# A change to a kernel

A Trainium2 kernel in raw Bass. Each change is traced through the code before it is run; then its result is given, and at the end why.

## The inputs

The reference program's inputs, by name, type and shape:

~~~text
x: float32 [8, 100, 512]
ctx_1024: float32 [8, 722, 512]
mask_BxS2_bk0: bool [8, 722]
g_xattn: float32 [2]
g_ffn: float32 [2]
L0_xattn_ln_x_g: float32 [512]
L0_xattn_ln_x_b: float32 [512]
L0_xattn_ln_l_g: float32 [512]
L0_xattn_ln_l_b: float32 [512]
L0_xattn_Wq: float32 [512, 1024]
L0_xattn_Wkv: float32 [512, 2048]
L0_xattn_Wout: float32 [1024, 512]
L0_xattn_ln_o_g: float32 [512]
L0_xattn_ln_o_b: float32 [512]
L0_ffn_router_w: float32 [512, 4]
L0_ffn_router_b: float32 [4]
L0_ffn_w1: float32 [4, 512, 2048]
L0_ffn_w3: float32 [4, 512, 2048]
L0_ffn_w2: float32 [4, 2048, 512]
L1_xattn_Wq: float32 [512, 512]
L1_xattn_bq: float32 [512]
L1_xattn_Wk: float32 [512, 512]
L1_xattn_bk: float32 [512]
L1_xattn_Wv: float32 [512, 512]
L1_xattn_bv: float32 [512]
L1_xattn_Wo: float32 [512, 512]
L1_xattn_bo: float32 [512]
L1_ffn_Wg: float32 [8, 512]
L1_ffn_W1: float32 [8, 1024, 512]
L1_ffn_W2: float32 [8, 1024, 512]
L1_ffn_W3: float32 [8, 512, 1024]
~~~

## The kernel

This version passes the check below. Parts that the changes do not touch are left out, as marked.

~~~python
import concourse.bass as bass
from concourse import mybir
from contextlib import ExitStack, contextmanager
F32 = mybir.dt.float32
F32R = mybir.dt.float32r
U8 = mybir.dt.uint8
ALU = mybir.AluOpType
ACT = mybir.ActivationFunctionType
AX = mybir.AxisListType
class Chain:
    def __init__(self, eng, sem):
        self.eng, self.sem, self.base, self.n = eng, sem, 1, 0
# ... lines 13 to 24 left out
class RoutingAhead:
    def __init__(self, nc, name, ctx, x_shape, router_t, bias, logits):
        B, M, D = x_shape
        P = 128
        KD, E = D // P, router_t.shape[1]
        self.router_t, self.bias, self.experts = router_t, bias, E
        self.loads = 1 if bias is None else 2
        self.loaded, self.stored = (nc.alloc_semaphore(f"{name}_ahead_{n}") for n in ("loaded", "stored"))
        self.logits = logits[:, 0:B * E].rearrange("p (b e) -> p b e", e=E)
        self.r_t = ctx.enter_context(nc.sbuf_tensor(f"{name}_ahead_r_t", [P, KD, E], F32))
        if bias is not None:
            self.r_bias = ctx.enter_context(nc.sbuf_tensor(f"{name}_ahead_r_bias", [P, E], F32))
        self.xn_dram = nc.dram_tensor(f"{name}_xn", [B * M, D], F32, kind="Internal").ap()
    def load(self, eng):
        E = self.experts
        eng.dma_start(self.r_t[:, :, :], self.router_t.rearrange("(k p) e -> p k e", p=128), allow_slow_non_contiguous=True).then_inc(self.loaded, 16)
        if self.bias is not None:
            eng.dma_start(self.r_bias[:, :], self.bias.rearrange("(a e) -> a e", a=1).to_broadcast([128, E])).then_inc(self.loaded, 16)
def perceiver_attention(nc, ctx_rows, x_in, keep_mask, ln_x_g, ln_x_b, ln_l_g, ln_l_b, wq, wkv, wout,
                        ln_o_g, ln_o_b, gate, x_out, ahead):
    B, M, D = x_in.shape
    N = ctx_rows.shape[1]
    P = 128
    HD = 64
# ... lines 49 to 51 left out
    KD = D // P
    KEYS = N + M
    CT = (N + P - 1) // P
# ... lines 55 to 57 left out
    KT = (KEYS + P - 1) // P
    END = KT - 1
# ... lines 60 to 64 left out
    BANK = 512
# ... lines 66 to 72 left out
    QP = PAIRS // 2
    HM = HB * M
    with ExitStack() as ctx:
        def sb(name, shape, dt=F32, where=ctx):
            return where.enter_context(nc.sbuf_tensor("a_" + name, shape, dt))
        def ps(name, shape):
            return ctx.enter_context(nc.psum_tensor("a_" + name, shape, F32))
        def sem(name):
            return nc.alloc_semaphore("a_" + name)
# ... lines 82 to 89 left out
        rows = sb("rows", [P, CT, D])
# ... lines 91 to 108 left out
        probs_t = sb("probs_t", [P, 2, KT * M])
# ... lines 110 to 197 left out
        y_ready = sem("y_ready")
# ... lines 199 to 245 left out
        for part in range(2):
# ... lines 247 to 275 left out
        def wait_read(eng, *keys):
            for bank in range(2):
                uses = [kv_use[key] for key in keys if kv_use[key] % 2 == bank]
                if uses:
                    eng.wait_ge(kv_free[bank], max(uses) // 2 + 1)
# ... lines 281 to 286 left out
        def _(sp):
            def load_rows(b):
                full = P * (CT - 1)
                sp.dma_start(rows[:, 0:CT - 1, :], ctx_rows[b, 0:full, :].rearrange("(t p) d -> p t d", p=P)).then_inc(rows_loaded, 16)
                sp.dma_start(rows[0:CROWS[-1], CT - 1, :], ctx_rows[b, full:N, :]).then_inc(rows_loaded, 16)
# ... lines 292 to 300 left out
            def load_weights(n):
                k, half = n % KD, n // KD
                sp.dma_start(stage[k], wkv[P * k:P * k + P, INNER * half:INNER * half + INNER]).then_inc(w_loaded[n], 16)
# ... lines 304 to 306 left out
            def store_normal(b):
                sp.wait_ge(xn_done, b + 1)
                sp.dma_start(ahead.xn_dram[M * b:M * b + M, :], normal_of(b)).then_inc(ahead.stored, 16)
            for h in range(2):
                sp.dma_start(lat[0:M, HB * h:HB * h + HB, :], x_in[HB * h:HB * h + HB].rearrange("b p d -> p b d")).then_inc(l_loaded[h], 16)
# ... lines 312 to 324 left out
            sp.dma_start(res[0:M, :], x_in[0, :, :]).then_inc(res_loaded, 16)
# ... lines 326 to 348 left out
            for b in range(B):
# ... lines 350 to 355 left out
                sp.dma_start(v_sb[0:HD, :, END, :], vt_dram[b // 2 * 2:b // 2 * 2 + 2, first:first + HD, :].rearrange("u p d -> p u d")).then_inc(vt_loaded, 16)
# ... lines 357 to 361 left out
                if b:
                    sp.wait_ge(x_done, b)
                    sp.dma_start(x_out[b - 1, :, :], tail[0:M, :]).then_inc(x_stored, 16)
                    sp.dma_start(res[0:M, :], x_in[b, :, :]).then_inc(res_loaded, 16)
# ... lines 366 to 376 left out
            sp.wait_ge(ahead.stored, 16 * B)
        @block.gpsimd
        def _(pool):
            pool.sem_inc(pool_chain, 1)
# ... lines 381 to 410 left out
        def _(act):
# ... lines 412 to 417 left out
            def prepare(p, t):
# ... lines 419 to 423 left out
                nc.scalar.activation(kvin_hi[p % 2][:, :, c:c + n], src, ACT.Copy).then_inc(in_hi_done, 1)
# ... lines 425 to 431 left out
            def values(i, v):
                half, t = divmod(v, END)
# ... lines 434 to 439 left out
                nc.scalar.activation(v_sb[0:n, half, t, :], kv_bank("v", i, v)[0:n, 0:HALF], ACT.Copy).then_inc(kv_sem("v", i, v), 1)
            def tail_values(u):
                act.wait_ge(v_ready, u + 1)
                nc.scalar.activation(wout_sb[:, u, :], kv_bank("tail", u), ACT.Copy).then_inc(kv_sem("tail", u), 1)
            def keys(n, part):
                c, w = PART[part]
                act.wait_ge(k_ready, 2 * n + part + 1)
                if n:
                    act.wait_ge(s_ready, 2 * n)
                nc.scalar.activation(k_hi[:, c:c + w], kv_bank("k", n, part)[:, 0:w], ACT.Copy).then_inc(k_hi_done, 1)
            def move_t(n, x):
# ... lines 451 to 454 left out
                nc.scalar.activation(probs_t[:, x, M * a:M * b], t_ps[:, 0:M * (b - a)], ACT.Copy).then_inc(ta_done, 1)
            def move_next(b):
# ... lines 457 to 459 left out
                nc.scalar.activation(xn_t[:, :, :], turn_bank(b).rearrange("p (k q) -> p k q", q=P)[:, :, 0:M], ACT.Copy).then_inc(turn_sem(b), 1)
# ... lines 461 to 464 left out
            def weights(n):
# ... lines 466 to 468 left out
                nc.scalar.activation((wk_hi, wv_hi)[n // KD][:, n % KD, :], stage[n % KD], ACT.Copy).then_inc(w_hi_done, 1)
            def high_latents(h):
                for k in range(KD):
                    act.wait_ge(lat_t_done, KD * h + k + 1)
                    nc.scalar.activation(lt_hi[:, k, HM * h:HM * h + HM], lat_t[:, k, HM * h:HM * h + HM], ACT.Copy).then_inc(lt_hi_done, 1)
# ... lines 474 to 531 left out
        def _(pe):
# ... lines 533 to 557 left out
            def values(i, v):
                half, t = divmod(v, END)
# ... lines 560 to 571 left out
            def tail_values(u):
                pair, half = divmod(u, 2)
# ... lines 574 to 579 left out
            def keys(n, part, ks):
# ... lines 581 to 583 left out
                if ks[0] == 0:
                    if hp == 0:
                        wait_read(pe, *(("in", i, t) for t in range(NEED[part])))
                        if part:
                            pe.wait_ge(lt_loaded, 32 * (i + 1) + 32 * ((i + 1) // 2))
                    wait_kv("k", n, part)
# ... lines 590 to 619 left out
            def attend(n):
                i, hp = divmod(n, PAIRS)
                half = hp // QP
                pe.wait_ge(ta_done, 2 * n + 2)
                pe.wait_ge(tb_done, 2 * n + 2)
                if hp % QP == 0:
                    wait_read(pe, *(("v", i, END * half + t) for t in range(END)))
# ... lines 627 to 634 left out
            def finish(i):
# ... lines 636 to 640 left out
                ins.then_inc(y_ready, 1)
# ... lines 642 to 650 left out
            def route_next(b):
                if b == 0:
                    pe.wait_ge(ahead.loaded, 16 * ahead.loads)
# ... lines 654 to 664 left out
            def finish_last(*ks):
# ... lines 666 to 670 left out
                if ks[-1] == PAIRS - 1:
                    ins.then_inc(y_ready, 1)
# ... lines 673 to 743 left out
        def _(dve):
            dve.sem_inc(chain, 1)
# ... lines 746 to 783 left out
            def keys(n, part):
                c, w = PART[part]
                dve.wait_ge(k_hi_done, 2 * n + part + 1)
                nc.vector.tensor_tensor(k_lo[:, c:c + w], kv_bank("k", n, part)[:, 0:w], k_hi[:, c:c + w].bitcast(F32),
                                        ALU.subtract).then_inc(kv_sem("k", n, part), 1)
# ... lines 789 to 798 left out
            def move_t(n, x):
# ... lines 800 to 803 left out
                nc.vector.tensor_copy(probs_t[:, x, M * a:M * b], t_ps[:, 0:M * (b - a)]).then_inc(tb_done, 1)
            def move_o(n):
                i, hp = divmod(n, PAIRS)
                dve.wait_ge(o_ready, n + 1)
                if i:
                    dve.wait_ge(y_ready, i)
                nc.vector.tensor_copy(out_t[:, hp, :], o_ps[:, 0:M]).then_inc(o_free, 1)
            def project(i):
                dve.wait_ge(y_ready, i + 1)
                if i:
                    dve.wait_ge(xt_ready, i)
                    dve.wait_ge(ahead.stored, 16 * i)
# ... lines 816 to 823 left out
            def finish(i):
                y = y_bank(i) if i == B - 1 else tail
                own.link(nc.vector.scalar_tensor_tensor(tail[0:M, :], y[0:M, :], mean_var[0:M, OUT, 0:1], gain_o[0:M, :], ALU.subtract, ALU.mult))
                if i == B - 1:
                    dve.sem_inc(kv_sem("y", i), 1)
# ... lines 829 to 841 left out
            def keep_logits(b):
                dve.wait_ge(routed, b + 1)
                if b == 0:
                    dve.wait_ge(ahead.loaded, 16 * ahead.loads)
                nc.vector.tensor_tensor(ahead.logits[0:M, b, :], route_bank(b)[0:M, 0:ahead.experts], ahead.r_bias[0:M, :], ALU.add).then_inc(route_sem(b), 1)
            def weights(n):
# ... lines 848 to 965 left out
TOP = 2
# ... lines 967 to 971 left out
PARTS = (slice(0, 96), slice(96, 100))
class ExpertTensors:
    def __init__(self, nc, name, ctx, B, tokens, D, E, core, last):
        P = 128
        KD, FG = D // P, HIDDEN // E
        def sb(n, shape, dt=F32, where=ctx):
            return where.enter_context(nc.sbuf_tensor(f"{name}_{n}", shape, dt))
        self.wab_hi = sb("wab_hi", [P, E, KD, 2 * FG], F32R)
        with ExitStack() as early:
            self.wab_raw = sb("wab_raw", [P, E, KD, 2 * FG], where=early)
        self.wab_lo = sb("wab_lo", [P, E, KD, 2 * FG], F32R)
        with ExitStack() as front:
            self.scratch = sb("scratch", [P, 5200], where=front)
            self.at_row = sb("at_row", [P, B * TOP, P], F32R, where=front)
            self.in_slot = sb("in_slot", [P, B * TOP, 2, slots(tokens, E)], F32R, where=front)
        self.y_got = self.x_res = None
        if last:
            with ExitStack() as back:
                self.y_got = sb("y_got", [P, B, TOP, D], where=back)
                self.x_res = sb("x_res", [P, B, D], where=back)
        self.x_hi = sb("x_hi", [P, core, KD, P], F32R)
        self.x_lo = sb("x_lo", [P, core, KD, P], F32R)
def gated_experts(nc, name, x_in, routing, pieces, gate, gates, y_pairs, x_out, core, tensors=None, ahead=None, handed=None):
    B, M, D = x_in.shape
    P = 128
    T = B * M
    PAD = B // 2
    KD = D // P
    E = routing.experts
    FG = HIDDEN // E
    FC = FG // P
    G = pieces.shape[0]
# ... lines 1004 to 1006 left out
    SLOTS = slots(T, E)
    CORE, TAIL = core, SLOTS - core
    RING = 4
    BANK = 512
# ... lines 1011 to 1014 left out
    PAIR = 2
# ... lines 1016 to 1018 left out
    with ExitStack() as ctx:
        def sb(n, shape, dt=F32, where=ctx):
            return where.enter_context(nc.sbuf_tensor(f"{name}_{n}", shape, dt))
        def sem(n):
            return nc.alloc_semaphore(f"{name}_{n}")
        if tensors is None:
            tensors = ExpertTensors(nc, name, ctx, B, T, D, E, core, x_out is not None)
# ... lines 1026 to 1043 left out
        def cut(*dims):
# ... lines 1045 to 1052 left out
            return piece
        chosen = cut(B, E)
        sums = [cut(PAD + B, E) for _ in range(4)]
        pos = cut(B, E)
        above, equal = (cut(B, E, E) for _ in range(2))
        before, starts_of = (cut(E, E) for _ in range(2))
# ... lines 1059 to 1062 left out
        slot_at = cut(SLOTS + 1)
        token = cut(1)
        unused_at = cut(SLOTS)
        token_of = cut(B)
        pair_of = cut(B, TOP)
        reached = cut(B * TOP, SLOTS + 1)
        filled = cut(E, TILES)
        count, start, end = cut(E), cut(E), cut(E)
        passed = cut(SLOTS, E)
        expert_f = cut(SLOTS)
        banks = ctx.enter_context(nc.psum_tensor(f"{name}_banks", [P, 8, BANK], F32))
        H, HT_T, Y = 0, 2, 4
        POS, CONST = 0, 7
        EARLY = 6
# ... lines 1077 to 1083 stand in the diff
        const_done = sem("const_done")
        tanh_done = sem("tanh_done")
        iota_ready = sem("iota_ready")
        shift_done = sem("shift_done")
        exp_done = sem("exp_done")
        chosen_done = sem("chosen_done")
# ... lines 1090 to 1099 left out
        raw_loaded = [both(f"raw_loaded{n}") for n in range(RING)]
# ... lines 1101 to 1103 left out
        h_ready, s_done, h_done, t_ready = both("h_ready"), both("s_done"), both("h_done"), both("t_ready")
        hi_done, lo_done, y_ready, add_done = both("hi_done"), both("lo_done"), both("y_ready"), both("add_done")
        block = ctx.enter_context(nc.Block())
        H0, LO0, ADD0, LOW0 = 2, 2, 4, 1
        SIZE = (CORE, TAIL)
# ... lines 1109 to 1118 left out
        def wait_low(eng, q, g, c):
            eng.wait_ge((wlo_pool, wlo_dve)[by_dve(g, c)][q], LOW0 + low_count[g, c])
# ... lines 1121 to 1133 left out
        def wait_raw(eng, q, n):
            if q == 0 and n < DIRECT:
                eng.wait_ge(direct_loaded[n // 2], 16)
            elif in_place(n):
                g, c = divmod(n, PIECES)
                eng.wait_ge(place_loaded[(c - NEAR) // PAIR][q], 16 * g)
            else:
                turn, slot = divmod(ringed[q].index(n), RING)
                eng.wait_ge(raw_loaded[slot][q], 16 * (turn + 1))
# ... lines 1143 to 1156 left out
        def _(sp):
            for n in range(0, DIRECT, 2):
                sp.dma_start(y_acc[:, n:n + 2, :], pieces[0, n:n + 2, :, :].rearrange("c p d -> p c d")).then_inc(direct_loaded[n // 2], 16)
            def load(q, n):
                g, c = divmod(n, PIECES)
                if in_place(n):
                    if c == NEAR:
                        sp.wait_ge(h_ready[q], SIZE[q] * g)
                    if (c - NEAR) % PAIR == 0:
                        to = tensors.wab_raw[:, :, :, :].rearrange("p e k f -> p (e k f)")[:, BANK * c:BANK * (c + PAIR)].rearrange("p (c d) -> p c d", d=D)
                        sp.dma_start(to, pieces[g, c:c + PAIR, :, :].rearrange("c p d -> p c d")).then_inc(place_loaded[(c - NEAR) // PAIR][q], 16)
                    return
                slot = ringed[q].index(n)
                if slot >= RING:
                    wait_low(sp, q, *divmod(ringed[q][slot - RING], PIECES))
# ... lines 1172 to 1174 left out
                sp.dma_start(raw[:, slot % RING, :], pieces[g, c, :, :]).then_inc(raw_loaded[slot % RING][q], 16)
            sp.dma_start(tanh_g[:, :], gate.to_broadcast([P, 1])).then_inc(c_loaded, 16)
            def load_again():
                if x_out is not None:
                    sp.dma_start(x_res[0:M, :, :], x_in.rearrange("b p d -> p b d")).then_inc(x_again, 16)
            for n in range(DIRECT, G * PIECES):
                load(0, n)
            sp.wait_ge(expert_done, 2)
            used = sp.value_load(expert[0:1, SLOTS:SLOTS + 1], min_val=0, max_val=SLOTS)
            with sp.If(used > CORE):
                for n in range(G * PIECES):
# ... lines 1186 to 1198 stand in the diff
            rows = y_pairs[1:1 + TOP * T, :].rearrange("(b m k) d -> m b (k d)", m=M, k=TOP)
            for b in range(B):
                for p in PARTS:
                    sp.dma_start(of_tokens(y_got[p, b:b + 1, :, :]), rows[p, b:b + 1, :]).then_inc(y_loaded[b], 16)
            stores = 0
            for b in range(B):
# ... lines 1205 to 1210 left out
        def _(pool):
            for q in range(2):
                pool.sem_inc(wlo_pool[q], LOW0)
# ... lines 1214 to 1221 left out
            for n in range(4):
                nc.gpsimd.memset(sums[n][:, 0:PAD, :], 0.0).then_inc(const_done, 1)
# ... lines 1224 to 1235 left out
            def gather_rows(q):
                for s in range(SIZE[q]):
# ... lines 1238 to 1242 left out
                    if q == 0 and s + 1 == min(AHEAD, CORE):
                        pool.sem_inc(gathered, 1)
            def scatter_sums(q):
                for s in range(SIZE[q]):
                    n = FIRST[q] + s
                    pool.wait_ge(add_done[q], ADD0 + SIZE[q] * (G - 1) + s + 1)
                    nc.gpsimd.indirect_dma_start(y_pairs[:, :], bass.IndirectOffsetOnAxis(ap=rows_at[:, 1, n:n + 1], axis=0),
                                                 y_acc[:, s, :], None).then_inc(y_scattered, 16)
            pool.wait_ge(rows_done, 1)
            gather_rows(0)
            pool.wait_ge(expert_done, 2)
            used = pool.value_load(expert[0:1, SLOTS:SLOTS + 1], min_val=0, max_val=SLOTS)
            low_weights(0, 0, G * PIECES)
            scatter_sums(0)
            with pool.If(used > CORE):
                pool.wait_ge(y_scattered, 16 * CORE)
# ... lines 1259 to 1264 stand in the diff
                n = PIECES * g + c
                wait_raw(act, q, n)
                nc.scalar.activation(split_dst(wab_hi, wy_hi, c), raw_of(q, n), ACT.Copy).then_inc(whi_done[q], 1)
            def split_inner(q, g):
                act.wait_ge(h_ready[q], SIZE[q] * g)
                for c in range(LAST):
                    split(q, g, c)
            def move_tokens(q, s):
                act.wait_ge(st_ready[q], s + 1)
                nc.scalar.activation(x_hi[:, s, :, :], token_bank(s).rearrange("p (k q) -> p k q", q=P), ACT.Copy).then_inc(xhi_done[q], 1)
            def high_hidden(q, g, s):
                act.wait_ge(t_ready[q], SIZE[q] * g + s + 1)
                nc.scalar.activation(ht_hi[:, s, :, :], banks[:, HT_T + s % 2, 0:FG].rearrange("p (f t) -> p f t", t=P),
                                     ACT.Copy).then_inc(hi_done[q], 1)
            def group(q, g, turning):
                for s in range(SIZE[q]):
                    n = SIZE[q] * g + s
                    act.wait_ge(h_ready[q], n + 1)
                    if n >= 2:
                        act.wait_ge(t_ready[q], n - 1)
                    nc.scalar.activation(h_sb[:, s % 2, :], banks[:, H + s % 2, 0:FG], ACT.Silu).then_inc(s_done[q], 1)
# ... lines 1286 to 1289 left out
                    for c in last_pieces(q, g, s):
                        if g:
                            act.wait_ge(y_ready[q], SIZE[q] * g)
# ... lines 1293 to 1303 left out
            used = act.value_load(expert[0:1, SLOTS:SLOTS + 1], min_val=0, max_val=SLOTS)
            move_tokens(0, 0)
            move_tokens(0, 1)
            for g in range(G):
                group(0, g, g == 0)
                if g + 1 < G:
                    split_inner(0, g + 1)
            with act.If(used > CORE):
                act.wait_ge(add_done[0], ADD0 + CORE * G)
                for c in range(LAST):
                    split(1, 0, c)
                for s in range(TAIL):
                    move_tokens(1, s)
                for g in range(G):
# ... lines 1318 to 1325 stand in the diff
            nc.tensor.matmul(banks[:, CONST, 0:P], ones, earlier, start=True, stop=True)
            nc.tensor.matmul(banks[:, CONST, P:P + 1], earlier, ones[:, 0:1], start=True, stop=True).then_inc(iota_ready, 1)
            pe.wait_ge(chosen_done, 1)
            flat = "p b e -> p (b e)"
            nc.tensor.matmul(banks[:, POS, B * E:2 * B * E], ones[0:M, :], chosen[0:M, :, :].rearrange(flat), start=True, stop=True).then_inc(count_ready, 1)
            nc.tensor.matmul(banks[0:M, POS, 0:B * E], earlier[0:M, 0:M], chosen[0:M, :, :].rearrange(flat), start=True, stop=True).then_inc(count_ready, 1)
# ... lines 1332 to 1337 left out
            for i in range(B * TOP):
                if i % B == 0:
                    pe.wait_ge(at_row_done, i // B + 1)
                ins = nc.tensor.matmul(banks[:, CONST, 0:2 * SLOTS], at_row[0:M, i, :], in_slot[0:M, i, :, :].rearrange("p t s -> p (t s)"),
                                       start=(i == 0), stop=(i == B * TOP - 1))
            ins.then_inc(rows_ready, 1)
            slot_expert += [expert_of(s) for s in range(EARLY, CORE)]
# ... lines 1345 to 1352 left out
            def hidden(q, g, s, e):
# ... lines 1354 to 1357 left out
                ins.then_inc(h_ready[q], 1)
# ... lines 1359 to 1364 left out
            def project(q, g, s, e):
# ... lines 1366 to 1370 left out
                ins.then_inc(y_ready[q], 1)
            def first_group(q, turning, experts):
                size = SIZE[q]
# ... lines 1374 to 1391 left out
            def other_groups(q, experts):
                size = SIZE[q]
# ... lines 1394 to 1425 left out
            with pe.If(used > CORE):
                pe.wait_ge(add_done[0], ADD0 + CORE * G)
                for s in range(TAIL):
                    turn_tokens(1, s)
                pe.wait_ge(xlo_done[1], TAIL)
# ... lines 1431 to 1434 left out
        def _(dve):
            dve.sem_inc(chain, 1)
            for q in range(2):
                dve.sem_inc(h_done[q], H0)
                dve.sem_inc(lo_done[q], LO0)
                dve.sem_inc(add_done[q], ADD0)
                dve.sem_inc(wlo_dve[q], LOW0)
# ... lines 1442 to 1479 left out
            nc.vector.tensor_scalar(expert[:, 0:SLOTS], expert_f[0:1, :], float(E - 1), None, ALU.min).then_inc(expert_done, 1)
# ... lines 1481 to 1512 left out
            nc.vector.tensor_copy(rows_at[:, 0, :], banks[:, CONST, 0:SLOTS]).then_inc(rows_done, 1)
# ... lines 1514 to 1516 left out
            nc.vector.tensor_copy(expert[:, SLOTS:SLOTS + 1], end[0:1, E - 1:E]).then_inc(expert_done, 1)
# ... lines 1518 to 1525 left out
            def add(q, g, s):
                n = SIZE[q] * g + s
                dve.wait_ge(y_ready[q], n + 1)
                if g == 0:
                    nc.vector.tensor_copy(y_acc[:, s, :], banks[:, Y + s % 4, :]).then_inc(add_done[q], 1)
                else:
                    dve.wait_ge(add_done[q], ADD0 + n - SIZE[q] + 1)
                    nc.vector.tensor_tensor(y_acc[:, s, :], y_acc[:, s, :], banks[:, Y + s % 4, :], ALU.add).then_inc(add_done[q], 1)
            def group(q, g, turning):
                size = SIZE[q]
                for s in range(size):
                    n = size * g + s
                    dve.wait_ge(s_done[q], n + 1)
                    nc.vector.tensor_tensor(h_sb[:, s % 2, :], h_sb[:, s % 2, :], banks[:, H + s % 2, FG:2 * FG], ALU.mult).then_inc(h_done[q], 1)
# ... lines 1540 to 1569 left out
            used = dve.value_load(expert[0:1, SLOTS:SLOTS + 1], min_val=0, max_val=SLOTS)
            for g in range(G):
                group(0, g, g == 0)
            with dve.If(used > CORE):
                dve.wait_ge(add_done[0], ADD0 + CORE * G)
                for c in range(LAST):
                    split(1, 0, c)
                for s in range(TAIL):
                    low_tokens(1, s)
                for g in range(G):
                    group(1, g, False)
            if x_out is None:
# ... lines 1582 to 1587 left out
                                                         ALU.mult, ALU.add)
                    if k == 0:
                        own.link(ins)
                ins.then_inc(x_done, 1)
class ContextAhead:
    def __init__(self, nc, ctx, over, tokens, ctx_pieces, wk_t, wv_t):
# ... lines 1594 to 1642 stand in the diff
def strided_attention(nc, x_in, y_pairs, gates, ahead, sums, wq_t, bias_qkv, wo_t, bo, gate, x_out, routing):
    B, M, D = x_in.shape
    P = 128
    H = 16
    HD = D // H
    KD = D // P
    QH = P // HD
    HH = H // 2
    T = B * M
    HT = T // 2
    HB = B // 2
    BJ = ahead.width // QH
    J = BJ // B
    BANK = 512
    RING = sums.RING
    EPS = 1e-5
    SCALE = HD ** -0.5
    with ExitStack() as ctx:
        def sb(n, shape, dt=F32, where=ctx):
            return where.enter_context(nc.sbuf_tensor("g_" + n, shape, dt))
        def sem(n):
            return nc.alloc_semaphore("g_" + n)
        with ExitStack() as early:
            first_lo = sb("first_lo", [P, RING, TOP, D], F32R, where=early)
        sb("sums", [P, (RING * TOP + B) * D])
        y_got, x_mid, sums_of, x_loaded, y_loaded = sums.y_got, sums.x_mid, sums.of, sums.x_loaded, sums.y_loaded
        with ExitStack() as early:
            wo_raw, _, wq_raw = (sb(n, [P, KD, D], where=early) for n in ("wo_raw", "between", "wq_raw"))
        wo_lo, wo_hi = (sb(n, [P, KD, D], F32R) for n in ("wo_lo", "wo_hi"))
        wq_lo, wq_hi = (sb(n, [P, KD, D], F32R) for n in ("wq_lo", "wq_hi"))
        k_bd = sb("k_bd", [P, KD, B, QH * J])
        v_t = sb("v_t", [P, KD, BJ])
# ... lines 1675 to 1681 left out
        ident = sb("ident", [P, P])
        stats = sb("stats", [P, B, 6])
        mean_var = sb("mean_var", [P, B, 2])
        std = sb("std", [P, B])
        rstd = sb("rstd", [P, B])
        xn_hi, xn_lo = ahead.xn_hi, ahead.xn_lo
# ... lines 1688 to 1696 stand in the diff
        next_t = [room[b // fits][:, KD * M * (b % fits):KD * M * (b % fits + 1)].rearrange("p (k q) -> p k q", q=M) for b in range(B)]
        v_nat = y_got[:, :, :, :].rearrange("p u k d -> p (u k) d")
        banks = ctx.enter_context(nc.psum_tensor("g_banks", [P, 8, BANK], F32))
        S, VN, TP, O, Y = 0, 4, 4, 6, 7
        c_loaded = sem("c_loaded")
        bias_loaded = sem("bias_loaded")
# ... lines 1703 to 1732 left out
        t_done = sem("t_done")
# ... lines 1734 to 1755 left out
        def fill_bank(*key):
            return banks[:, bank_use[key] % 4, :]
        def fill_free(*key):
            return bank_free[bank_use[key] % 4]
        def s_banks(n):
            return banks[0:M, S + 2 * (n % 2):S + 2 * (n % 2) + 2, :]
        block = ctx.enter_context(nc.Block())
# ... lines 1763 to 1768 stand in the diff
            ahead.load_piece(sp, 2)
            ahead.load_piece(sp, 3)
            sp.wait_ge(mid_done, B)
            sp.dma_start(wo_raw[:, :, :], wo_t).then_inc(wo_loaded, 16)
            sp.dma_start(tanh_g[:, :], gate.to_broadcast([P, 1])).then_inc(c_loaded, 16)
            sp.dma_start(bo_b[0:M, :], bo.rearrange("(a n) -> a n", a=1).to_broadcast([M, D])).then_inc(c_loaded, 16)
# ... lines 1775 to 1779 left out
            for b in range(B):
                sp.wait_ge(x_done, b + 1)
                sp.dma_start(x_out[b, :, :], x_mid[0:M, b, :]).then_inc(x_stored, 16)
# ... lines 1783 to 1790 left out
        def _(pool):
# ... lines 1792 to 1798 left out
            for b in range(B):
                pool.wait_ge(norm_done, b + 1)
                nc.gpsimd.tensor_tensor(x_mid[0:M, b, :], x_mid[0:M, b, :], bo_b[0:M, :], ALU.add).then_inc(base_done, 1)
        @block.scalar
        def _(act):
            act.wait_ge(bias_loaded, 16)
            nc.scalar.activation(q_bias[:, :], bias[:, 0, :], ACT.Copy, scale=SCALE).then_inc(q_bias_done, 1)
# ... lines 1806 to 1812 left out
            def move_values(c):
                act.wait_ge(kv_ready, 2 * c + 2)
                nc.scalar.activation(v_t[:, c, :], fill_bank("v", c)[:, 0:BJ], ACT.Identity, bias=bias[:, 2, c:c + 1]).then_inc(fill_free("v", c), 1)
# ... lines 1816 to 1819 left out
            def move_tokens(b):
                act.wait_ge(xt_ready, b + 1)
                nc.scalar.activation(xn_hi[:, :, M * b:M * b + M], fill_bank("x", b).rearrange("p (k q) -> p k q", q=P)[:, :, 0:M],
                                     ACT.Copy).then_inc(xhi_done, 1)
# ... lines 1824 to 1832 left out
            for k in range(KD):
                nc.scalar.activation(wq_hi[:, k, :], wq_raw[:, k, :], ACT.Copy).then_inc(wq_hi_done, 1)
# ... lines 1835 to 1852 left out
            def element(b):
                act.wait_ge(vn_ready, b + 1)
                if b == 0:
                    act.wait_ge(mid_done, B)
                nc.scalar.activation(v_nat[0:J, b, :], banks[0:J, VN + b % 4, :], ACT.Copy).then_inc(vn_done, 1)
            def exponent(n):
                act.wait_ge(sub_done, n + 1)
                nc.scalar.activation(probs[0:M, n % 2, :], probs[0:M, n % 2, :], ACT.Exp).then_inc(exp_done, 1)
            def move_t(n, r):
# ... lines 1862 to 1868 stand in the diff
                nc.scalar.activation(std[0:M, b], mean_var[0:M, b, 1], ACT.Sqrt, bias=eps[0:M, :]).then_inc(next_std, 1)
            def move_next(b):
                act.wait_ge(next_turned, b + 1)
                nc.scalar.activation(next_t[b], banks[:, b % 3, :].rearrange("p (k q) -> p k q", q=P)[:, :, 0:M], ACT.Copy).then_inc(next_moved, 1)
            for b in range(B):
                element(b)
# ... lines 1875 to 1877 left out
            for k in range(KD):
                nc.scalar.activation(wo_hi[:, k, :], wo_raw[:, k, :], ACT.Copy).then_inc(wo_hi_done, 1)
            act.wait_ge(c_loaded, 32)
            nc.scalar.activation(tanh_g[:, :], tanh_g[:, :], ACT.Tanh).then_inc(tanh_done, 1)
            for n in range(B):
# ... lines 1883 to 1887 left out
                nc.scalar.activation(xn_hi[:, :, M * n:M * n + M], banks[:, O, 0:KD * M].rearrange("p (k q) -> p k q", q=M),
                                     ACT.Copy).then_inc(ohi_done, 1)
# ... lines 1890 to 1898 left out
            for b in GROUPS[2]:
                move_next(b)
        @block.tensor
        def _(pe):
            pe.wait_ge(ahead.w_loaded, 32)
            def wait_bank(*key):
# ... lines 1905 to 1918 stand in the diff
                wait_bank("x", b)
                for k in range(KD):
                    ins = nc.tensor.transpose(fill_bank("x", b)[:, P * k:P * k + M], x_norm[b // HB][0:M, b % HB, P * k:P * k + P], ident[0:M, 0:M])
                ins.then_inc(xt_ready, 1)
            def queries(n):
                h, m = divmod(n, KD)
                wait_bank("q", n)
                t = slice(HT * h, HT * h + HT)
                c = slice(P * m, P * m + P)
                for k in range(KD):
                    ins = three(nc, fill_bank("q", n)[:, 0:HT], wq_hi[:, k, c], wq_lo[:, k, c], xn_hi[:, k, t], xn_lo[:, k, t] if h else first_lo[:, k, :],
                                k == 0, k == KD - 1)
                ins.then_inc(q_ready, 1)
            def half(h):
# ... lines 1933 to 1938 left out
            for b in range(HB):
                tokens(b)
# ... lines 1941 to 1948 left out
            def element(b):
                if b >= 4:
                    pe.wait_ge(vn_done, b - 3)
                for c in range(KD):
                    ins = nc.tensor.transpose(banks[0:J, VN + b % 4, P * c:P * c + P], v_t[:, c, J * b:J * b + J], ident[:, :])
                ins.then_inc(vn_ready, 1)
            def scores(n):
                if n >= 2:
                    pe.wait_ge(sub_done, n - 1)
                for c in range(KD):
                    at = QH * J * (c % 2)
                    ins = nc.tensor.matmul(s_banks(n)[:, c // 2, at:at + QH * J], q_t[n // HB][c][:, M * (n % HB):M * (n % HB) + M], k_bd[:, c, n, :], start=True, stop=True)
                ins.then_inc(s_ready, 1)
            def transposes(n, r):
                if 4 * n + r >= 2:
                    pe.wait_ge(t_done, 4 * n + r - 1)
                for x in range(4):
                    h = 4 * r + x
                    ins = nc.tensor.transpose(banks[0:J, TP + r % 2, M * x:M * x + M], probs[0:M, n % 2, J * h:J * h + J], ident[0:M, 0:M])
                ins.then_inc(t_ready, 1)
            def attend(n):
                pe.wait_ge(t_done, 4 * n + 4)
                if n:
# ... lines 1972 to 1978 stand in the diff
                pe.wait_ge(olo_done, n + 1)
                if n:
                    pe.wait_ge(x_done, n)
                else:
                    pe.wait_ge(wo_lo_done, KD)
                t = slice(M * n, M * n + M)
                for k in range(KD):
                    ins = three(nc, banks[0:M, Y, :], xn_hi[:, k, t], xn_lo[:, k, t], wo_hi[:, k, :], wo_lo[:, k, :], k == 0, k == KD - 1)
                ins.then_inc(out_ready, 1)
            def turn_next(b):
# ... lines 1989 to 1992 left out
                for k in range(KD):
                    ins = nc.tensor.transpose(banks[:, b % 3, P * k:P * k + M], x_next[b // HB][0:M, b % HB, P * k:P * k + P], ident[0:M, 0:M])
                ins.then_inc(next_turned, 1)
            def route_next(b):
# ... lines 1997 to 1999 left out
                E = routing.experts
                for k in range(KD):
                    ins = nc.tensor.matmul(banks[0:M, ROUTED, E * b:E * b + E], next_t[b][:, k, :], routing.r_t[:, k, :], start=(k == 0), stop=(k == KD - 1))
# ... lines 2003 to 2035 left out
        def _(dve):
            dve.sem_inc(chain, 1)
            own = Chain(dve, chain)
            def combine(b):
                if b % RING == 0:
                    dve.wait_ge(x_loaded[b // RING], 32)
# ... lines 2042 to 2045 left out
                dve.sem_inc(mid_done, 1)
# ... lines 2047 to 2058 left out
            def low_tokens(b):
                dve.wait_ge(xhi_done, b + 1)
                t = slice(M * b, M * b + M)
                nc.vector.tensor_tensor(xn_lo[:, :, t] if b >= HB else first_lo[:, :, t], fill_bank("x", b).rearrange("p (k q) -> p k q", q=P)[:, :, 0:M],
                                        xn_hi[:, :, t].bitcast(F32), ALU.subtract).then_inc(fill_free("x", b), 1)
# ... lines 2064 to 2082 left out
            def rows(t, n):
                return t[0:M, n % 2, :, :].unsqueeze(3).to_broadcast([M, 2, HH, J])
            def lower(n):
# ... lines 2086 to 2090 left out
                nc.vector.tensor_tensor(probs[0:M, n % 2, :].rearrange("p (r h j) -> p r h j", h=HH, j=J), s, rows(s_max, n), ALU.subtract).then_inc(sub_done, 1)
            def divide(n):
# ... lines 2093 to 2097 left out
                nc.vector.tensor_tensor(p, p, rows(s_sum, n), ALU.mult).then_inc(p_done, 1)
# ... lines 2099 to 2148 left out
            nc.vector.tensor_copy(routing.logits[0:M, :, :], banks[0:M, ROUTED, 0:B * routing.experts].rearrange("p (b e) -> p b e", e=routing.experts))
def flamingo_layers(nc, x, ctx_1024, mask_BxS2_bk0, g_xattn, g_ffn,
# ... lines 2151 to 2154 left out
    B, M, D = x.shape
    P = 128
    x1, x3 = (nc.dram_tensor(f"x_after_{n}", x.shape, F32, kind="Internal").ap() for n in (1, 3))
    y1, y2 = (nc.dram_tensor(f"y_{n}", [1 + TOP * B * M + P * slots(B * M, w.shape[1]), D], F32, kind="Internal").ap()
              for n, w in enumerate((f_router_w, m_wg_t)))
    with ExitStack() as ctx:
        logits = ctx.enter_context(nc.sbuf_tensor("logits", [P, B * m_wg_t.shape[1]], F32))
        route1 = RoutingAhead(nc, "f", ctx, x.shape, f_router_w, f_router_b, logits)
        route2 = RoutingAhead(nc, "m", ctx, x.shape, m_wg_t, None, logits)
        gates = ctx.enter_context(nc.sbuf_tensor("gates", [P, B, TOP], F32))
        with nc.cleanup_on_exit():
            perceiver_attention(nc, ctx_1024, x, mask_BxS2_bk0, a_ln_x_g, a_ln_x_b, a_ln_l_g, a_ln_l_b, a_wq, a_wkv, a_wout,
                                a_ln_o_g, a_ln_o_b, g_xattn[0:1], x1, route1)
        least = -(-B * M * TOP // P)
        even = m_wg_t.shape[1] * -(-B * M * TOP // m_wg_t.shape[1] // P)
        with nc.cleanup_on_exit(), ExitStack() as held:
            with ExitStack() as early:
# ... lines 2172 to 2178 stand in the diff
        with nc.cleanup_on_exit():
            gated_experts(nc, "m", x3, route2, m_pieces, g_ffn[1:2], gates, y2, out, even)
_INS = ["x_rolled", "ctx_1024", "mask_BxS2_bk0", "g_xattn", "g_ffn",
        "L0_xattn_ln_x_g", "L0_xattn_ln_x_b", "L0_xattn_ln_l_g", "L0_xattn_ln_l_b", "L0_xattn_Wq", "L0_xattn_Wkv",
        "L0_xattn_Wout", "L0_xattn_ln_o_g", "L0_xattn_ln_o_b",
        "L0_ffn_router_w", "L0_ffn_router_b",
        "g_wq_t", "g_wk_t", "g_wv_t", "g_wo_t", "g_bias_qkv", "L1_xattn_bo", "g_ctx",
        "m_wg_t", "f_pieces", "m_pieces"]
def weight_pieces(np, w_a, w_b, w_y):
    E, D, F = w_a.shape
    P = 128
    KD, FG = D // P, HIDDEN // E
    G, FC = F // FG, FG // P
    ab = np.stack([np.asarray(w).reshape(E, KD, P, G, FG) for w in (w_a, w_b)], axis=4)
    ab = ab.transpose(3, 2, 0, 1, 4, 5).reshape(G, P, -1, D).transpose(0, 2, 1, 3)
    y = np.asarray(w_y).reshape(E, G, FC, P, D).transpose(1, 0, 2, 3, 4).reshape(G, E * FC, P, D)
    return np.ascontiguousarray(np.concatenate([ab, y], axis=1))
def context_pieces(np, rows, heads, together):
    B, N, D = rows.shape
    P = 128
    J, C = N // heads, heads // together
    a = rows[:, 0:J * heads, :].reshape(B, J, C, together, D // P, P)
    return np.ascontiguousarray(a.transpose(2, 4, 5, 3, 0, 1).reshape(C, D // P, P, together * B * J))
def kernel(**inputs):
# ... lines 2203 to 2218 left out
    for name in _INS:
        a = _np.ascontiguousarray(inputs[name])
        arrays[name] = a
        args.append(nc.dram_tensor(name, a.shape, _mybir.dt.from_np(a.dtype), kind="ExternalInput").ap())
    args.append(nc.dram_tensor("out", inputs["x"].shape, F32, kind="ExternalOutput").ap())
# ... lines 2224 to 2226 left out
~~~

## The check

Each version is built for the chip and then run in the instruction-level simulator with its race detector on. The run must end, and the outputs must be finite and agree with the reference within bounds. A version can fail by a data race, a semaphore race, a deadlock, NaN or inf, wrong values, a read of memory that it has not written, or a refusal by the build. The simulator fills memory that was never written with NaN and refuses most reads of bytes that still belong to an earlier tile.

## Change 1, to the kernel above

~~~diff
--- before.py
+++ after.py
@@ -1077,7 +1077,7 @@
         direct_loaded = [sem(f"direct_loaded{n}") for n in range((DIRECT + 1) // 2)]
         c_loaded = sem("c_loaded")
         rows_loaded = [sem(f"rows_loaded{n}") for n in range(SLOTS)]
-        y_scattered = sem("y_scattered")
+        y_scattered = sem("y_scattered") if handed is None else handed.scattered
         y_loaded = [sem(f"y_loaded{b}") for b in range(B)]
         x_again = sem("x_again")
         x_stored = sem("x_stored")
@@ -1186,13 +1186,35 @@
                     load(1, n)
                 sp.wait_ge(h_ready[1], TAIL * G)
                 load_again()
-                sp.wait_ge(y_scattered, 16 * SLOTS)
+                if ahead is not None:
+                    ahead.load_keys(sp)
+                    ahead.load_values(sp)
+                    ahead.load_piece(sp, 0)
+                    sp.wait_ge(y_ready[1], TAIL * G)
+                    handed.load_stream(sp)
+                else:
+                    sp.wait_ge(y_scattered, 16 * SLOTS)
             with sp.Else():
-                sp.wait_ge(h_ready[0], CORE * G)
-                load_again()
-                sp.wait_ge(y_scattered, 16 * CORE)
+                if ahead is not None:
+                    done = CORE * (G - 1)
+                    sp.wait_ge(h_ready[0], done + 4)
+                    ahead.load_keys(sp)
+                    ahead.load_part(sp, 0, 0)
+                    sp.wait_ge(h_ready[0], done + 6)
+                    ahead.load_part(sp, 0, 1)
+                    sp.wait_ge(h_ready[0], done + 8)
+                    ahead.load_values(sp)
+                    sp.wait_ge(h_ready[0], done + 9)
+                    ahead.load_part(sp, 0, 2)
+                    sp.wait_ge(h_ready[0], done + 12)
+                    ahead.load_part(sp, 0, 3)
+                    sp.wait_ge(y_ready[0], CORE * G)
+                    handed.load_stream(sp)
+                else:
+                    sp.wait_ge(h_ready[0], CORE * G)
+                    load_again()
+                    sp.wait_ge(y_scattered, 16 * CORE)
             if x_out is None:
-                handed.load_half(sp, 0)
                 return
             def of_tokens(t):
                 return t.rearrange("p b k d -> p b (k d)")
@@ -1259,6 +1281,9 @@
                 gather_rows(1)
                 low_weights(1, 0, G * PIECES)
                 scatter_sums(1)
+                pool.wait_ge(y_scattered, 16 * SLOTS)
+            if handed is not None:
+                pool.sem_inc(handed.tail_done, 1)
         @block.scalar
         def _(act):
             def split(q, g, c):
@@ -1318,8 +1343,6 @@
                     group(1, g, False)
                     if g + 1 < G:
                         split_inner(1, g + 1)
-            if ahead is not None:
-                ahead.start(act)
         @block.tensor
         def _(pe):
             pe.wait_ge(const_done, 5)
@@ -1594,49 +1617,74 @@
         self.ctx_pieces, self.wk_t, self.wv_t = ctx_pieces, wk_t, wv_t
         KD, P, self.width = ctx_pieces.shape[1:]
         W = wk_t.shape[2]
+        PIECE = KD * self.width
         def sb(n, shape, dt=F32, where=ctx):
             return where.enter_context(nc.sbuf_tensor("ahead_" + n, shape, dt))
-        w, self.pieces, self.rest, xn = [], [], [], []
-        for c, tensor in enumerate(over):
-            room = KD * self.width + (KD * W if c < 2 else 0)
-            size = 1
-            for d in tensor.shape[1:]:
-                size *= d
-            if c < 2:
-                w.append(sb(("wk", "wv")[c], [P, KD, W]))
-                with ExitStack() as early:
-                    xn.append(sb(("xn_hi", "xn_lo")[c], [P, KD, tokens], F32R, where=early))
-            self.pieces.append(sb(f"piece{c}", [P, KD, self.width]))
-            self.rest.append(sb(f"rest{c}", [P, size - room]))
-        self.wk, self.wv = w
-        self.xn_hi, self.xn_lo = xn
-        self.flat = [t[:, :, :].rearrange("p k n -> p (k n)") for t in self.pieces]
+        def area(tensors):
+            size = 0
+            for tensor in tensors:
+                n = 1
+                for d in tensor.shape[1:]:
+                    n *= d
+                size += n
+            return size
+        weights, rows = area(over[0:2]), area(over[2:4])
+        whole = []
+        with ExitStack() as early:
+            self.xn_lo = sb("xn_lo", [P, KD, tokens], F32R, where=early)
+        whole += (sb(f"piece{c}", [P, PIECE]) for c in (1, 2))
+        last = [sb("piece3_end", [P, PIECE // 2])]
+        self.rest_w = sb("rest_w", [P, weights - 2 * PIECE - PIECE // 2])
+        self.wk, self.wv = (sb(n, [P, KD, W]) for n in ("wk", "wv"))
+        last.insert(0, sb("piece3", [P, PIECE // 2]))
+        sb("between", [P, rows // 2 - 2 * KD * W - PIECE // 2])
+        with ExitStack() as early:
+            self.xn_hi = sb("xn_hi", [P, KD, tokens], F32R, where=early)
+        whole.insert(0, sb("piece0", [P, PIECE]))
+        self.rest_x = sb("rest_x", [P, rows // 2 - PIECE])
+        self.flat, self.last = [t[:, :] for t in whole], [t[:, :] for t in last]
         self.w_loaded = nc.alloc_semaphore("ahead_w_loaded")
+        self.PARTS = (KD, 1, 1, 2)
         self.piece_loaded = [nc.alloc_semaphore(f"ahead_piece_loaded{c}") for c in range(4)]
-    def start(self, eng):
+    def piece(self, c, k):
+        half = self.ctx_pieces.shape[1] // 2
+        t, k = (self.flat[c], k) if c < 3 else (self.last[k // half], k % half)
+        return t[:, self.width * k:self.width * k + self.width]
+    def load_keys(self, eng):
         eng.dma_start(self.wk[:, :, :], self.wk_t).then_inc(self.w_loaded, 16)
+    def load_values(self, eng):
         eng.dma_start(self.wv[:, :, :], self.wv_t).then_inc(self.w_loaded, 16)
-        self.load_piece(eng, 0)
+    def load_part(self, eng, c, part):
+        KD = self.ctx_pieces.shape[1]
+        n = KD // self.PARTS[c]
+        to = self.flat[c][:, n * self.width * part:n * self.width * (part + 1)] if c < 3 else self.last[part]
+        eng.dma_start(to.rearrange("p (k n) -> p k n", n=self.width),
+                      self.ctx_pieces[c, n * part:n * part + n].rearrange("k p n -> p k n")).then_inc(self.piece_loaded[c], 16)
     def load_piece(self, eng, c):
-        eng.dma_start(self.pieces[c][:, :, :], self.ctx_pieces[c].rearrange("k p n -> p k n")).then_inc(self.piece_loaded[c], 16)
+        for part in range(self.PARTS[c]):
+            self.load_part(eng, c, part)
 class SumsAhead:
     RING = 4
-    def __init__(self, nc, ctx, x_in, y_pairs):
+    def __init__(self, nc, ctx, x_in, y_pairs, core):
         B, M, D = x_in.shape
         P = 128
-        self.x_in, self.y_pairs, self.M = x_in, y_pairs, M
+        self.core, self.x_in, self.y_pairs, self.M = core, x_in, y_pairs, M
         self.y_got = ctx.enter_context(nc.sbuf_tensor("sums_y_got", [P, self.RING, TOP, D], F32))
         self.x_mid = ctx.enter_context(nc.sbuf_tensor("sums_x_mid", [P, B, D], F32))
         self.y_more = ctx.enter_context(nc.sbuf_tensor("sums_y_more", [P, B - self.RING, TOP, D], F32))
         self.x_loaded = [nc.alloc_semaphore(f"sums_x_loaded{h}") for h in range(2)]
         self.y_loaded = [nc.alloc_semaphore(f"sums_y_loaded{b}") for b in range(B)]
+        self.scattered, self.tail_done = (nc.alloc_semaphore("sums_" + n) for n in ("scattered", "tail_done"))
     def of(self, b):
         return self.y_got[0:self.M, b, :, :] if b < self.RING else self.y_more[0:self.M, b - self.RING, :, :]
+    def load_stream(self, eng):
+        R = self.RING
+        for h in range(2):
+            for p in PARTS:
+                eng.dma_start(self.x_mid[p, R * h:R * h + R, :], self.x_in[R * h:R * h + R, p, :].rearrange("b p d -> p b d")).then_inc(self.x_loaded[h], 16)
     def load_half(self, eng, h):
-        M, half = self.M, range(self.RING * h, self.RING * h + self.RING)
-        for p in PARTS:
-            eng.dma_start(self.x_mid[p, half.start:half.stop, :], self.x_in[half.start:half.stop, p, :].rearrange("b p d -> p b d")).then_inc(self.x_loaded[h], 16)
-        for b in half:
+        M = self.M
+        for b in range(self.RING * h, self.RING * h + self.RING):
             rows = self.y_pairs[1 + TOP * M * b:1 + TOP * M * (b + 1), :].rearrange("(m k) d -> m (k d)", k=TOP)
             for p in PARTS:
                 eng.dma_start(self.of(b).rearrange("p k d -> p (k d)")[p, :], rows[p, :]).then_inc(self.y_loaded[b], 16)
@@ -1688,9 +1736,9 @@
         x_norm = [y_got[:, :, 0, :], ahead.flat[0][:, KD * T:KD * T + HB * D].rearrange("p (b d) -> p b d", d=D)]
         first_lo = first_lo[:, :, 1, 0:HT]
         q_late = ahead.flat[2][:, 0:KD * HT].rearrange("p (k t) -> p k t", t=HT)
-        q_t = [[*(ahead.rest[2][:, HT * k:HT * k + HT] for k in range(KD - 1)), ahead.rest[3][:, 0:HT]], [q_late[:, k, :] for k in range(KD)]]
+        q_t = [[*(ahead.rest_x[:, HT * k:HT * k + HT] for k in range(KD - 1)), ahead.rest_w[:, 0:HT]], [q_late[:, k, :] for k in range(KD)]]
         probs = ahead.flat[2][:, KD * T:KD * T + 2 * H * J].rearrange("p (u n) -> p u n", u=2)
-        probs_t = ahead.flat[3][:, 0:2 * H * M].rearrange("p (u n) -> p u n", u=2)
+        probs_t = [t[:, 0:H * M] for t in ahead.last]
         x_next = [t[:, KD * T:KD * T + HB * D].rearrange("p (b d) -> p b d", d=D) for t in ahead.flat[0:2]]
         room = [t[:, :, :].rearrange("p k n -> p (k n)") for t in (ahead.wk, ahead.wv)]
         fits = room[0].shape[1] // (KD * M)
@@ -1763,6 +1811,9 @@
         @block.sync
         def _(sp):
             sp.dma_start(bias[:, :, :], bias_qkv).then_inc(bias_loaded, 16)
+            sp.wait_ge(sums.tail_done, 1)
+            sp.wait_ge(sums.scattered, 16 * sums.core)
+            sums.load_half(sp, 0)
             sp.dma_start(wq_raw[:, :, :], wq_t).then_inc(wq_loaded, 16)
             ahead.load_piece(sp, 1)
             sums.load_half(sp, 1)
@@ -1862,7 +1913,7 @@
                 act.wait_ge(t_ready, 4 * n + r + 1)
                 if n >= 2:
                     act.wait_ge(o_ready, n - 1)
-                nc.scalar.activation(probs_t[0:J, n % 2, 4 * M * r:4 * M * r + 4 * M], banks[0:J, TP + r % 2, 0:4 * M], ACT.Copy).then_inc(t_done, 1)
+                nc.scalar.activation(probs_t[n % 2][0:J, 4 * M * r:4 * M * r + 4 * M], banks[0:J, TP + r % 2, 0:4 * M], ACT.Copy).then_inc(t_done, 1)
             def next_deviations(g):
                 act.wait_ge(next_var, g + 1)
                 b = slice(GROUPS[g][0], GROUPS[g][-1] + 1)
@@ -1905,14 +1956,14 @@
                 if bank_use[key] >= 4:
                     pe.wait_ge(fill_free(*key), bank_use[key] // 4)
             def context(c):
-                pe.wait_ge(ahead.piece_loaded[c], 16)
+                pe.wait_ge(ahead.piece_loaded[c], 16 * ahead.PARTS[c])
                 for kind, w in (("k", ahead.wk), ("v", ahead.wv)):
                     wait_bank(kind, c)
                     for k in range(KD):
                         for r in range(QH):
                             h = QH * c + r
                             ins = nc.tensor.matmul(fill_bank(kind, c)[HD * r:HD * r + HD, 0:BJ], w[:, k, HD * h:HD * h + HD],
-                                                   ahead.pieces[c][:, k, BJ * r:BJ * r + BJ], start=(k == 0), stop=(k == KD - 1))
+                                                   ahead.piece(c, k)[:, BJ * r:BJ * r + BJ], start=(k == 0), stop=(k == KD - 1))
                     ins.then_inc(kv_ready, 1)
             def tokens(b):
                 pe.wait_ge(norm_done, b + 1)
@@ -1972,7 +2023,7 @@
                     pe.wait_ge(olo_done, n)
                 for h in range(H):
                     p, c = HD * (h % QH), M * (h // QH)
-                    ins = nc.tensor.matmul(banks[p:p + HD, O, c:c + M], v_nat[0:J, n, HD * h:HD * h + HD], probs_t[0:J, n % 2, M * h:M * h + M],
+                    ins = nc.tensor.matmul(banks[p:p + HD, O, c:c + M], v_nat[0:J, n, HD * h:HD * h + HD], probs_t[n % 2][0:J, M * h:M * h + M],
                                            start=True, stop=True)
                 ins.then_inc(o_ready, 1)
             def project(n):
@@ -2172,7 +2223,7 @@
                 tensors = ExpertTensors(nc, "f", early, B, B * M, D, f_router_b.shape[0], least + least % 2, False)
             ahead = ContextAhead(nc, held, (tensors.wab_hi, tensors.wab_lo, tensors.x_hi, tensors.x_lo), B * M, g_ctx, g_wk_t, g_wv_t)
             with ExitStack() as early:
-                sums = SumsAhead(nc, early, x1, y1)
+                sums = SumsAhead(nc, early, x1, y1, least + least % 2)
             with nc.cleanup_on_exit():
                 gated_experts(nc, "f", x1, route1, f_pieces, g_ffn[0:1], gates, y1, None, least + least % 2, tensors, ahead, sums)
             strided_attention(nc, x1, y1, gates, ahead, sums, g_wq_t, g_bias, g_wo_t, g_bo, g_xattn[1:2], x3, route2)
~~~

### Trace

1. The hunks in order.
 - `y_scattered` becomes `handed.scattered` for the first expert layer.
 - The sync queue's tail and `Else` branches now load `wk`, `wv` and piece 0, then `load_stream`. `load_half(sp, 0)` leaves this layer.
 - The gpsimd queue gains a wait for `16 * SLOTS` and an increment of `handed.tail_done`.
 - `ahead.start(act)` is removed.
 - `ContextAhead` gets a new layout, with parts per piece. `SumsAhead` gets `core`, two semaphores and `load_stream`.
 - In `strided_attention`, `q_t` and `probs_t` get new homes, and sync waits twice before `load_half(sp, 0)`.
 - `probs_t` indexing changes in `move_t` and `attend`; `context` waits for `16 * PARTS[c]`; the constructor passes `core`.

2. Sizes. `PARTS` ends at 100, so M = 100. `RING` 4 in two halves gives B = 8, and T = 800. One bank per token row gives D = 512 and KD = 4. `least` = ceil(1600/128) = 13, so CORE = 14. HD = 32, QH = 4, and width = 32J. The old `rest[2]` had 7168 - 128J elements and held 3 * 400, so J <= 46. The old `flat[0]` held 3200 + 2048 = 5248, so J >= 41. PIECE lies between 5248 and 5888 elements.

3. Does the new layout fit? `x_hi` has 14 * 512 = 7168 elements, so `rows // 2` = 7168. With W = 512, `between` = 7168 - 4096 - 64J, which is 128 at J = 46 and 448 at J = 41: positive. `rest_x` = 7168 - PIECE >= 1280, and `q_t` uses 1200. For the weights, the old layout needed 128J + 2048 <= one `wab` tensor, so `weights` >= 2 * (PIECE + 2048) = 2 * PIECE + 4096. After 2.5 * PIECE, `rest_w` has at least 4096 - 2944 = 1152, against the 400 used. The totals equal the old area, so nothing behind it moves.

4. Do the pieces come out in the right list order? `whole` gets pieces 1 and 2, then `insert(0, piece0)`. `last` gets the end half, then `insert(0, ...)`. So `flat` is 0, 1, 2 and `last` is first half, end half. `piece(3, 2)` gives `last[1]` with k = 0, and `load_part` with part 1 writes `ctx_pieces[3, 2:4]` there. These agree.

5. `xn_lo` is opened and closed just before piece 1 and `xn_hi` just before piece 0. Each therefore starts where its piece starts, as before. `x_norm[1]` and `x_next` begin at KD * T = 3200, just past the 3200 elements of `xn_hi` and `xn_lo`. No new overlap.

6. Is `wk` loaded over live tokens in the `Else` branch? `wk` is elements 0 to 2047 of `x_hi`, that is slots 0 to 3. The line `sp.wait_ge(h_ready[0], done + 4)` with done = 14 * (G - 1) passes when the last group's hidden matmuls of slots 0 to 3 have completed; TensorE matmuls complete in program order by the Trainium skill's tensor engine page. `wv` is elements 2048 to 4095, slots 4 to 7, behind `done + 8`. Closed, given the slot order that `h_ready` counts elsewhere (`act.wait_ge(h_ready[q], n + 1)`).

7. Piece 0 lies at the start of `x_lo`, in four parts of at most 1472 elements.
 - Part 0 ends at 1472: three slots, with a wait for 4.
 - Part 1 ends at 2944 <= 3072: six slots, with a wait for 6.
 - Part 2 ends at 4416 <= 4608: nine slots, with a wait for 9.
 - Part 3 ends at 5888 <= 6144: twelve slots, with a wait for 12.
 Every part is covered at the largest J. In the tail branch `h_ready[1] >= TAIL * G` covers all slots.

8. Do the counts match? `w_loaded` gets 32 in either branch, and PE waits for 32. `piece_loaded[0]` gets 4 * 16 = 64, pieces 1 and 2 get 16, piece 3 gets 32; `16 * ahead.PARTS[c]` asks 64, 16, 16, 32. These are full totals, so the DMA page's warning about intermediate counts does not bite. `x_loaded[h]` gets two times 16, and `combine` waits for 32.

9. Can `load_half(sp, 0)` read `y_pairs` too early? Without a tail, 14 scatters give 16 * 14 = 224, the whole total, and sync waits for 224. With a tail, 224 could be met by a mixture if tail scatters were in flight. However, gpsimd waits for `16 * CORE` before them and for `16 * SLOTS` before `pool.sem_inc(handed.tail_done, 1)`, and sync waits for `tail_done` first. Closed. Both semaphores are allocated outside the inner `cleanup_on_exit`, like `w_loaded`, so they survive it.

10. Does a waiter lose its partner? Sync no longer has an explicit wait on `y_scattered` in this layer, while gpsimd still issues all the scatters and increments `tail_done` on both paths. Sync in the next layer waits on nothing that depends on later sync work. The second expert layer passes `handed=None`, keeps its local semaphore and its sync waits, and the extra gpsimd wait is met by its SLOTS scatters. No cycle.

11. `load_stream` writes `x_mid` after `y_ready[0] >= CORE * G`, while the last DVE `add` and the scatters may still use `y_acc`. `x_mid` lies 16 KiB to 32 KiB past the end of the context area, over tensors of the expert layer. Does it meet `y_acc`? The order of those tensors is in omitted lines. If the 16 KiB past PE-read output weights lies there, the wait suffices; the printed lines show no overlap with `y_acc`.

12. Sync no longer has an explicit wait on `y_scattered` before `strided_attention` begins. Its early writes without the scatter wait are `bias`, `k_bd`, `v_t` and small constants, which start 64 KiB or more past the same base (32 KiB sums, 32 KiB weights). `wq_raw`, `y_got` and `y_more` come after the wait on the same sync queue. Whether `y_acc` or `rows_at` reaches beyond 64 KiB rests on omitted allocation lines. No printed line shows a race there.

13. `probs_t[n % 2]` is 1600 elements in a half piece of at least 2624. The `o_ready, n - 1` wait still guards the reuse of each half, and both halves are last read by `context(3)`, as the single piece was. `q_t[0]` in `rest_x` and `rest_w` shares no bytes with any piece or with `wk` and `wv`.

14. Weighing. Sizes, counts, part thresholds and the tail handover all close. The riskiest new access is `load_stream` into `x_mid`, guarded by `sp.wait_ge(y_ready[0], CORE * G)`; it depends on placement not printed. Without a shown overlap, the forecast is a pass, with a data race as the alternative.

Verdict before the run: it passes the check (chance of passing: 66 in 100).

### Result

The version passed the check. It also gave the right result on a Trainium2 chip.

## Why change 1 passed

A near version failed with a data race:

~~~text
RaceCondition: Single-core race (core 0)
WRITE(ahead_xn_hi) without proper synchronization with prior op WRITE(ahead_piece1) that updates ahead_piece_loaded1 to 16, but this WRITE only waited on ahead_piece_loaded1 >= 0 since its last clear or decrement (48 increments before that are not counted). The prior op is SDMA packets on HWDGE queue of SP (qSPDynamicHW) engines 0,1,2,3,4,5,6,7,8,9,10,11,12,13,14,15 (#288 on engine 0).
[cut]
~~~

From that version to this one:

~~~diff
--- before.py
+++ after.py
@@ -1632,9 +1632,6 @@
         whole = []
         with ExitStack() as early:
-            self.xn_hi = sb("xn_hi", [P, KD, tokens], F32R, where=early)
-        whole.append(sb("piece1", [P, PIECE]))
-        with ExitStack() as early:
             self.xn_lo = sb("xn_lo", [P, KD, tokens], F32R, where=early)
-        whole.append(sb("piece2", [P, PIECE]))
+        whole += (sb(f"piece{c}", [P, PIECE]) for c in (1, 2))
         last = [sb("piece3_end", [P, PIECE // 2])]
         self.rest_w = sb("rest_w", [P, weights - 2 * PIECE - PIECE // 2])
@@ -1642,4 +1639,6 @@
         last.insert(0, sb("piece3", [P, PIECE // 2]))
         sb("between", [P, rows // 2 - 2 * KD * W - PIECE // 2])
+        with ExitStack() as early:
+            self.xn_hi = sb("xn_hi", [P, KD, tokens], F32R, where=early)
         whole.insert(0, sb("piece0", [P, PIECE]))
         self.rest_x = sb("rest_x", [P, rows // 2 - PIECE])
~~~

The easiest place to break was which piece shares bytes with `xn_hi`. Both normalized-token tensors open inside `ExitStack` blocks that close before the next `sb` call, so each takes the bytes of the piece that follows. This version puts `xn_lo` over `piece1` and, by opening `xn_hi` just before `whole.insert(0, sb("piece0", ...))`, puts `xn_hi` over `piece0`. The kernel before the change had the same pairing.

The near version put `xn_hi` over `piece1` and `xn_lo` over `piece2`. Its message names a write of `ahead_xn_hi` against the sync queue's DMA write of `ahead_piece1`, with no effective wait on `ahead_piece_loaded1`. ScalarE writes `xn_hi` for every `b` after `xt_ready`, from the first tokens on. `low_tokens` sends the first half to `first_lo` and writes `xn_lo` only for `b >= HB`, so the bytes of `piece1` are needed later. The piece under `xn_hi` must be loaded and read by the earliest token; `piece0` is loaded a layer earlier, and PE waits on it in `context(0)`. That `context(0)` precedes `tokens(0)`, and `context(1)` the second half, is likely: those PE lines are left out. The rule, that a DMA must be known complete, here by a wait for its full semaphore count, before a compute engine overwrites its bytes, comes from the message and from the DMA page of the Trainium skill.

The trace in hindsight. The forecast was right, but only partly for the deciding reason. Step 5 came nearest: it placed `xn_lo` on piece 1 and `xn_hi` on piece 0 "as before". It checked where the bytes start, and did not ask whether each piece's load and reads end before the token writes, which is what the near version broke. Steps 7, 8 and 9 correctly close the part thresholds, the counts of 64, 16, 16 and 32, and the scatter handover at 224.

Steps 11 and 12 rested on left-out allocation lines. The pass shows no race found there by the detector on the path that was run; whether that run took the tail branch is not printed.

To carry over. When a new layout moves DMA-loaded pieces under tensors that share their bytes, check for each pair that the first write of the overlay comes after a full wait on that piece's load and after its last read, not only that the sizes and offsets fit.
